# A change to a kernel

A Trainium2 kernel in raw Bass. Each change is traced through the code before it is run; then its result is given, and at the end why.

## The inputs

From the reference program:

~~~python
kernel_name = 'mk_adj_preln_d1_adj_r2_611691'
_drawn_inputs = setup_inputs
def setup_inputs(seed: int=0):
    np.random.seed(seed)
    _w = jnp.asarray
    def _rec_inputs():
        import jax
        import jax.numpy as jnp
        _gk = jax.random.key(seed)
        x = -0.0002928 + 1 * jax.random.normal(jax.random.fold_in(_gk, 1), (8192, 256), jnp.float32)
        _w = (1.0 + jnp.arange(8192, dtype=jnp.float32)) ** (-0.5)
        _w = _w / _w.mean()
        _pij = jnp.clip(0.00195312 * _w[:, None] * _w[None, :], 0.0, 1.0)
        _a = jax.random.uniform(jax.random.fold_in(_gk, 2), (8192, 8192)) < _pij
        adj = _a.astype(jnp.int32)
        return (x, adj)
    x, adj = _rec_inputs()
    def _L0_gnn_setup():
        import jax, jax.numpy as jnp
        import numpy as np
        N = 4096
        IN_F = 256
        OUT_F = 256
        ALPHA = 0.2
        key = jax.random.key(seed)
        k1, k2, k3, k4, k5 = jax.random.split(key, 5)
        inp = jax.random.normal(k1, (N, IN_F), dtype=jnp.float32)
        adj = jax.random.randint(k2, (N, N), 0, 2, dtype=jnp.int32)
        W1 = jax.random.normal(k3, (IN_F, OUT_F), dtype=jnp.float32) * (1.0 / np.sqrt(IN_F))
        b1 = jnp.zeros((OUT_F,), dtype=jnp.float32)
        a = jax.random.normal(k4, (2 * OUT_F,), dtype=jnp.float32) * (1.0 / np.sqrt(2 * OUT_F))
        a1 = a[:OUT_F]
        a2 = a[OUT_F:]
        b2 = jnp.zeros((), dtype=jnp.float32)
        return {'inp': inp, 'adj': adj, 'W1': W1, 'b1': b1, 'a1': a1, 'a2': a2, 'b2': b2}
    _L0_gnn_all = _L0_gnn_setup()
    _L0_gnn_in = {k: v for k, v in _L0_gnn_all.items() if k in ('W1', 'b1', 'a1', 'a2', 'b2')}
    del _L0_gnn_all
    return {'x': x, 'adj': adj, 'L0_gnn_W1': _L0_gnn_in['W1'], 'L0_gnn_b1': _L0_gnn_in['b1'], 'L0_gnn_a1': _L0_gnn_in['a1'], 'L0_gnn_a2': _L0_gnn_in['a2'], 'L0_gnn_b2': _L0_gnn_in['b2']}
def setup_inputs(seed=0):
    import zlib
    import numpy as np
    out = dict(_drawn_inputs(seed))
    spreads = {'L0_gnn_b1': (0.0, 0.1)}
    factors = {'L0_gnn_a1': 28.883}
    for name, (base, spread) in spreads.items():
        noise = np.random.default_rng([zlib.crc32(name.encode()), seed]).standard_normal(out[name].shape)
        drawn = base * np.exp(spread * noise) if base else spread * noise
        out[name] = jnp.asarray(drawn.astype(out[name].dtype))
    for name, factor in factors.items():
        out[name] = (out[name] * factor).astype(out[name].dtype)
    return out
~~~

## The kernel

This version passes the check below. Parts that the changes do not touch are left out, as marked.

~~~python
from contextlib import ExitStack
import concourse.bass as bass
from concourse import mybir
F32 = mybir.dt.float32
F16 = mybir.dt.float16
F8 = mybir.dt.float8e4
I32 = mybir.dt.int32
U32 = mybir.dt.uint32
ALU = mybir.AluOpType
ACT = mybir.ActivationFunctionType
AX_X = mybir.AxisListType.X
RMAX = bass.bass_isa.ReduceOp.max
P = 128
QUADS = 4
R = P // QUADS
ALPHA = 0.2
EPS = 1e-5
PLUS, MINUS = 0, 1
HIGH, LOW = 0, 1
LOW_SCALE = 4096.0
TABLE_SHIFT = 8.0 * 0.6931471805599453
ROUND = 12582912.0
MIXED, ONE_PLUS, ONE_MINUS = 0, 1, 2
MARGIN = 2.0 ** -20
CREDIT = {"s_last": 4, "s_tlast": 4, "s_mlast": 2, "s_mfirst": 1, "s_sum": 2, "s_half": 1,
          "s_lo": 4, "s_pick": 2}
def adjacency_attention(nc, x, adj, w1, b1, a1, a2, b2, out):
    N, F = x.shape
    QN = N // QUADS
    CH = QN // R
    FD = F + 1
    FE = F + 2
    KK = F // P
    PACK = 4
    PB = QN // (R * PACK)
    TILES = N // P
    PAIRS = TILES // 2
    GX = 8
    GROUPS = CH // GX
    RING = 4
    TB = 4
    HG = 2 * TB
    x_rows = x.rearrange("(g n) f -> g n f", g=QUADS)
    adj_rows = adj.rearrange("n (q j) -> (n q) j", q=QUADS)
    ctx = ExitStack()
    with ctx:
        def sb(name, shape, dt):
            return ctx.enter_context(nc.sbuf_tensor(name, shape, dt))
        def sem(name):
            return ctx.enter_context(nc.semaphore(name))
        tables = sb("tables", [P, 2, CH, 2, FE], F16)
        h32 = tables[:, PLUS, :, :, :].rearrange("p m a f -> p m (a f)").bitcast(F32)
        early = tables[:, MINUS, :, :, :].rearrange("p m a f -> p (m a f)").bitcast(F32)
        xs = early[:, 0:2 * GX * F].rearrange("p (u k f) -> p u k f", u=2, k=GX)
        hn = early[:, 4096:4096 + RING * F].rearrange("p (k f) -> p k f", k=RING)
        hnT = early[:, 5120:5120 + RING * F].rearrange("p (k a i) -> p k a i", k=RING, a=KK)
# ... lines 57 to 63 left out
        is_hi = sorting[:, 2048:2048 + 2 * HG * TILES].rearrange("p (s k t) -> p s k t", s=2, k=HG)
        picked = sorting[:, 3072:3072 + 4 * HG * TILES].rearrange("p (s k v t) -> p s k v t", s=2, k=HG, v=2)
        spread = sorting[:, 5120:5120 + QN].rearrange("p (m c) -> p m c", c=R)
        tau = sb("tau", [P, 2, QN], F32)
        work = sb("work", [P, 6 * 1024], F32)
        workb = work[:, :].bitcast(F8)
        masks = workb[:, 0:4 * QN].rearrange("p (g w e) -> p g w e", g=QUADS, e=PACK)
        turned = workb[:, 4 * QN:12 * QN].rearrange("p (s b i e) -> p s b i e", s=2, b=PB, e=PACK)
        scaled = work[:, 0:4 * TB * F].rearrange("p (s c k f) -> p s c k f", s=2, c=2, k=TB)
        ident = work[:, 4096:4096 + P]
        pick = work[:, 4224:4224 + QUADS * P].rearrange("p (g q r) -> p g q r", g=QUADS, q=QUADS)
        quad_ones = work[:, 4736:4736 + P]
        eye32 = work[:, 4864:4864 + R]
        all_ones = work[:, 4896:4896 + P]
        lower = work[:, 5024:5024 + P]
        count = work[:, 5152:5152 + P]
        row_no = work[:, 5280:5280 + CH]
        st = sb("st", [P, 2, CH], F32)
        late = sb("late", [P, 4 * FD + 6 * F], F32)
        parts = late[:, 0:4 * FD].rearrange("p (b c f) -> p b c f", b=2, c=2)
        xt = late[:, 4 * FD:4 * FD + 2 * F].rearrange("p (b f) -> p b f", b=2)
# ... lines 85 to 129 left out
        base = sb("base", [P, 1], F32)
        jump = sb("jump", [P, 3], F32)
        ends_i = sb("ends_i", [P, 2], I32)
        psi = sb("psi", [P, 2, QUADS, TILES], F32)
        psi_now = sb("psi_now", [P, 2, QUADS], F32)
        adj_idx = sb("adj_idx", [P, QUADS, TILES], U32)
        row_idx = sb("row_idx", [P, TILES], U32)
        adj_idx_now = sb("adj_idx_now", [P, 2, QUADS], U32)
# ... lines 138 to 142 left out
        fac = sb("fac", [P, 2, CH], F32)
        fac_low = sb("fac_low", [P, 2, CH], F32)
# ... lines 145 to 147 left out
        acc = [[[ctx.enter_context(nc.psum_tensor(f"acc{b}{c}{a}", [P, 512], F32)) for a in range(2)]
                for c in range(2)] for b in range(2)]
        bank = [acc[b][c][a] for b in range(2) for c in range(2) for a in range(2)]
        ROWS, CUM, MEAN, PICK_ROW, PICK_PSI = 6, 7, 5, 4, 7
# ... lines 152 to 170 left out
        s_spread = sem("s_spread")
        s_bc = sem("s_bc")
        s_tau = sem("s_tau")
        s_onehot = sem("s_onehot")
        s_pick = sem("s_pick")
        s_slot = sem("s_slot")
        s_quads = sem("s_quads")
        s_idx = sem("s_idx")
        s_gam = sem("s_gam")
        s_gl = sem("s_gl")
        s_eb = sem("s_eb")
        s_exp = sem("s_exp")
        s_fac = sem("s_fac")
        s_scx = sem("s_scx")
        s_scy = sem("s_scy")
        s_hi = sem("s_hi")
        s_lo = sem("s_lo")
        s_adj = [sem(f"s_adj{g}") for g in range(QUADS)]
        s_first = sem("s_first")
        s_last = sem("s_last")
# ... lines 191 to 203 left out
        s_half = sem("s_half")
# ... lines 205 to 207 left out
        s_dve = sem("s_dve")
        def wait_alone(eng, semaphore, value):
            eng.wait_ge(semaphore, value)
            eng.sem_inc(s_passed, 1)
        def list_ends(eng):
            eng.wait_ge(s_lists, 1)
            return [eng.value_load(ends_i[0:1, k:k + 1], min_val=0, max_val=TILES) for k in range(2)]
        def by_kind(eng, T, lists, make):
            with eng.If(T < lists[0]):
                make(ONE_PLUS)
            with eng.Else():
                with eng.If(T < lists[1]):
                    make(ONE_MINUS)
                with eng.Else():
                    make(MIXED)
        block = ctx.enter_context(nc.Block())
        @block.sync
        def _(sp):
            for k in range(GX):
                sp.dma_start(xs[:, 0, k, :], x_rows[:, k * R:(k + 1) * R, :]).then_inc(s_x[0][k], 16)
            sp.dma_start(w1_sb[:, :, 0:F], w1.rearrange("(a k) f -> k a f", a=KK)).then_inc(s_const, 16)
            sp.dma_start(a_bc[:, 0, :], a1.rearrange("(o f) -> o f", o=1).broadcast_to((P, F))).then_inc(s_const, 16)
            sp.dma_start(a_bc[:, 1, :], a2.rearrange("(o f) -> o f", o=1).broadcast_to((P, F))).then_inc(s_const, 16)
            sp.dma_start(b_bc[:, 0:F], b1.rearrange("(o f) -> o f", o=1).broadcast_to((P, F))).then_inc(s_const, 16)
            sp.dma_start(b2_bc[:, :], b2.rearrange("(o f) -> o f", o=1).broadcast_to((P, 1))).then_inc(s_const, 16)
            def load_group(u, half_, m0, after):
                for k in range(GX):
                    if after is not None:
                        sp.wait_ge(s_norm, after + k)
                    sp.dma_start(xs[:, half_, k, :], x_rows[:, bass.ds(m0 + k * R, R), :]).then_inc(s_x[half_][k], 16)
            load_group(1, 1, GX * R, None)
            with sp.Fori(1, GROUPS // 2) as v:
                for o in range(2):
                    load_group(None, o, v * (2 * GX * R) + o * GX * R, v * (2 * GX) + ((o - 2) * GX + 1))
        @block.gpsimd
        def _(pool):
            step = [0]
            def done(ins):
                step[0] += 1
                ins.then_inc(s_eye, 1)
                pool.wait_ge(s_eye, step[0])
# ... lines 249 to 266 left out
            done(nc.gpsimd.memset(hsum, 0.0))
            pool.wait_ge(s_h, 1)
            nc.gpsimd.tensor_tensor(hsum, hsum, h32[:, 0, 0:F], ALU.add).then_inc(s_hs, 1)
            with pool.Fori(1, CH) as m:
                pool.wait_ge(s_h, m + 1)
                pool.wait_ge(s_hs, m)
                nc.gpsimd.tensor_tensor(hsum, hsum, h32[:, m, 0:F], ALU.add).then_inc(s_hs, 1)
            pool.wait_ge(s_ends, 1)
            nc.gpsimd.partition_all_reduce(span[:, :], ends[:, :], P, RMAX).then_inc(s_span, 1)
            pool.wait_ge(s_fac, 1)
            with pool.Fori(0, CH // HG) as v:
                for o in range(2):
                    pool.wait_ge(s_lo, v * 4 + (2 * o - 2 + CREDIT["s_lo"]))
                    nc.gpsimd.tensor_tensor(
                        scaled[:, o, MINUS, :, :], h32[:, bass.ds(v * HG + o * TB, TB), 0:F],
                        fac_low[:, MINUS, bass.ds(v * HG + o * TB, TB)].rearrange("p (k i) -> p k i", i=1)
                        .broadcast_to((P, TB, F)), ALU.mult).then_inc(s_scy, 1)
            pool.wait_ge(s_idx, 1)
            def set_out(T, b, x_too, out_too, G):
                if not isinstance(G, int) or G > 1:
                    wait_alone(pool, s_xt[b], G * 16 - 16)
                if not isinstance(G, int) or G + b > 2:
                    wait_alone(pool, s_out[1 - b], G * 16 + (b * 16 - 32))
                last = nc.gpsimd.tensor_copy(adj_idx_now[:, b, :], adj_idx[:, :, bass.ds(T, 1)].rearrange("p g o -> p (g o)"))
                last.then_inc(s_ic, 1)
                if x_too:
                    nc.gpsimd.tensor_copy(x_idx_now[:, b:b + 1], row_idx[:, bass.ds(T - 2, 1)]).then_inc(s_ic, 1)
                else:
                    pool.sem_inc(s_ic, 1)
                if out_too:
                    nc.gpsimd.tensor_copy(out_idx_now[:, 1 - b:2 - b], row_idx[:, bass.ds(T - 3, 1)]).then_inc(s_ic, 1)
                else:
                    pool.sem_inc(s_ic, 1)
                wait_alone(pool, s_ic, T * 3 + 3)
# ... lines 301 to 306 left out
            def load_x(b):
                nc.gpsimd.indirect_dma_start(xt[:, b, :], None, x,
                                             bass.IndirectOffsetOnAxis(ap=x_idx_now[:, b:b + 1], axis=0))\
                  .then_inc(s_xt[b], 16)
            def store(S, b):
                wait_alone(pool, s_ot, S + 1)
                nc.gpsimd.indirect_dma_start(out, bass.IndirectOffsetOnAxis(ap=out_idx_now[:, b:b + 1], axis=0),
                                             ot[:, b, :], None)\
                  .then_inc(s_out[b], 16)
            def pair(G, with_x, with_out):
                for b in range(2):
                    T = G * 2 + b
                    set_out(T, b, with_x, with_out[b], G)
                    load_adj(T, b)
                    if with_x:
                        load_x(b)
                    if with_out[b]:
                        store(T - 3, 1 - b)
# ... lines 325 to 344 left out
        def _(act):
            act.wait_ge(s_dve, 1)
            def deviation(h):
                nc.scalar.activation(sd[:, h, :], mv[:, h, :, 1], ACT.Sqrt, bias=eps_col[:, :]).then_inc(s_sd, 1)
# ... lines 349 to 354 left out
            def group(m, h, nth, use, final):
# ... lines 356 to 367 left out
                copy_turned(m, GX - 1)
            act.wait_ge(s_var, 1)
            deviation(0)
            group(0, 0, 1, 1, False)
# ... lines 372 to 376 left out
            group(CH - GX, 1, GROUPS, GROUPS // 2, True)
            act.wait_ge(s_eb, 1)
            nc.scalar.activation(fac[:, PLUS, :], st[:, 1, :], ACT.Exp, bias=ebias[:, 0:1])
            nc.scalar.activation(fac[:, MINUS, :], st[:, 1, :], ACT.Exp, bias=ebias[:, 1:2], scale=ALPHA).then_inc(s_exp, 1)
            act.wait_ge(s_bc, 1)
            for q in range(QN // 512):
                nc.scalar.activation(tau[:, PLUS, 512 * q:512 * q + 512], bank[q][:, :], ACT.Copy)
                last = nc.scalar.activation(tau[:, MINUS, 512 * q:512 * q + 512], bank[q][:, :], ACT.Identity, scale=-1.0,
                                            bias=all_ones[:, 0:1])
            last.then_inc(s_tau, 1)
            act.wait_ge(s_fac, 1)
            with act.Fori(0, CH // HG) as v:
                for o in range(2):
                    act.wait_ge(s_lo, v * 4 + (2 * o - 2 + CREDIT["s_lo"]))
                    for k in range(TB):
                        last = nc.scalar.activation(scaled[:, o, PLUS, k, :], h32[:, v * HG + (o * TB + k), 0:F], ACT.Copy,
                                                    scale=fac_low[:, PLUS, bass.ds(v * HG + (o * TB + k), 1)])
                    last.then_inc(s_scx, 1)
                    act.wait_ge(s_scy, v * 2 + (o + 1))
                    nc.scalar.activation(tables[:, MINUS, bass.ds(v * HG + o * TB, TB), HIGH, 0:F], scaled[:, o, MINUS, :, :],
                                         ACT.Copy, scale=1.0 / LOW_SCALE).then_inc(s_hi, 1)
                    act.wait_ge(s_scx, v * 2 + (o + 1))
                    nc.scalar.activation(tables[:, PLUS, bass.ds(v * HG + o * TB, TB), HIGH, 0:F], scaled[:, o, PLUS, :, :],
                                         ACT.Copy, scale=1.0 / LOW_SCALE).then_inc(s_hi, 1)
            act.wait_ge(s_lo, 2 * (CH // TB) + CREDIT["s_lo"])
            for c in range(2):
                last = nc.scalar.activation(tables[:, c, :, HIGH, F], fac[:, c, :], ACT.Copy)
            last.then_inc(s_hi, 1)
            act.wait_ge(s_slot, 2)
            nc.scalar.activation(gamma[:, :], z[:, :], ACT.Exp, scale=-(1.0 - ALPHA)).then_inc(s_gam, 1)
            lists = list_ends(act)
            act.wait_ge(s_gam, 1)
            def tile(T, b, what):
                act.wait_ge(s_mlast, T + (1 + CREDIT["s_mlast"]))
                act.wait_ge(s_sum, T + (CREDIT["s_sum"] - 1))
                first = nc.scalar.activation(parts[:, b, 0, :], acc[b][0][HIGH][:, 0:FD], ACT.Copy)
                if what == MIXED:
                    nc.scalar.activation(parts[:, b, 1, :], acc[b][1][HIGH][:, 0:FD], ACT.Copy,
                                         scale=gamma[:, bass.ds(T, 1)]).then_inc(s_copy, 1)
                else:
                    first.then_inc(s_copy, 1)
                act.wait_ge(s_num, T + 1)
                act.wait_ge(s_half, T + CREDIT["s_half"])
                nc.scalar.activation(ex, parts[:, b, 0, 0:F], ACT.Exp, scale=rden[:, :])
                nc.scalar.activation(pos, parts[:, b, 0, 0:F], ACT.Relu, scale=rden[:, :]).then_inc(s_elu, 1)
            with act.Fori(0, PAIRS) as G:
                for b in range(2):
                    by_kind(act, G * 2 + b, lists, lambda what: tile(G * 2 + b, b, what))
        @block.vector
        def _(dve):
            chain = [0]
            def link(ins):
                chain[0] += 1
                ins.then_inc(s_dve, 1)
                dve.wait_ge(s_dve, chain[0])
            for name, semaphore in (("s_last", s_last), ("s_tlast", s_tlast), ("s_sum", s_sum),
                                    ("s_half", s_half), ("s_lo", s_lo)):
                dve.sem_inc(semaphore, CREDIT[name])
            link(nc.vector.memset(eps_col[:, :], EPS))
            link(nc.vector.memset(zero[:, :], 0.0))
            def statistics(h, use, n0):
                for k in range(GX):
                    dve.wait_ge(s_x[h][k], use * 16)
                    nc.vector.bn_stats(stats[:, h, k, :], xs[:, h, k, :]).then_inc(s_dve, 1)
                wait_alone(dve, s_dve, n0 + GX)
                for k in range(GX):
                    last = nc.vector.bn_aggr(mv[:, h, k, :], stats[:, h, k, :])
                    last.then_inc(s_var if k == GX - 1 else s_dve, 1)
            def scale_and_shift(h, nth, n0):
                dve.wait_ge(s_sd, nth)
                nc.vector.reciprocal(rstd[:, h, :], sd[:, h, :]).then_inc(s_dve, 1)
                dve.wait_ge(s_dve, n0 + 2 * GX)
                nc.vector.scalar_tensor_tensor(out=shift[:, h, :], in0=mv[:, h, :, 0], scalar=-1.0, in1=rstd[:, h, :],
                                               op0=ALU.mult, op1=ALU.mult).then_inc(s_rs, 1)
            def store_h(m, k):
                dve.wait_ge(s_hp, m + (k + 1))
                nc.vector.tensor_tensor(h32[:, m + k, 0:FE], bank[RING + k % RING][:, 0:FE], b_bc, ALU.add).then_inc(s_h, 1)
# ... lines 454 to 497 left out
            def threshold(dst, src, tmp):
                link(nc.vector.tensor_scalar(dst, src, span[:, 0:1], k2[:, :], ALU.add, ALU.mult))
                link(nc.vector.tensor_scalar(tmp, dst, -0.125, 0.625, ALU.max, ALU.min))
                link(nc.vector.tensor_scalar(dst, tmp, 1.25, -1.0, ALU.add, ALU.add))
# ... lines 502 to 547 left out
                                                op0=ALU.mult, op1=ALU.add))
            dve.wait_ge(s_mean, 1)
            link(nc.vector.tensor_scalar(hmean[:, :], bank[MEAN][:, 0:F], 1.0 / N, None, ALU.mult))
            E0 = chain[0]
            def rows_to_slots(v, o, j):
                m0 = v * (2 * HG) + o * HG
                wait_alone(dve, s_pick, j + (CREDIT["s_pick"] - 1))
                nc.vector.tensor_tensor(
                    is_lo[:, o, :, :], slot[:, 3, bass.ds(m0, HG)].rearrange("p (k i) -> p k i", i=1).broadcast_to((P, HG, P)),
                    count.rearrange("p (k i) -> p k i", k=1).broadcast_to((P, HG, P)), ALU.is_equal)
                nc.vector.tensor_tensor(
                    is_hi[:, o, :, :], slot[:, 2, bass.ds(m0, HG)].rearrange("p (k i) -> p k i", i=1).broadcast_to((P, HG, TILES)),
                    count[:, 0:TILES].rearrange("p (k i) -> p k i", k=1).broadcast_to((P, HG, TILES)), ALU.is_equal)\
                  .then_inc(s_dve, 1)
                dve.wait_ge(s_dve, j + (E0 + 1))
                nc.vector.tensor_tensor(
                    picked[:, o, :, 0, :], is_hi[:, o, :, :],
                    row_no[:, bass.ds(m0, HG)].rearrange("p (k i) -> p k i", i=1).broadcast_to((P, HG, TILES)), ALU.mult)
                nc.vector.tensor_tensor(
                    picked[:, o, :, 1, :], is_hi[:, o, :, :],
                    st[:, 0, bass.ds(m0, HG)].rearrange("p (k i) -> p k i", i=1).broadcast_to((P, HG, TILES)), ALU.mult)\
                  .then_inc(s_onehot, 1)
            def table_low(m0, o, j):
                for c, order in ((MINUS, 1), (PLUS, 2)):
                    dve.wait_ge(s_hi, j * 2 + order)
                    nc.vector.scalar_tensor_tensor(out=tables[:, c, bass.ds(m0, TB), LOW, 0:F],
                                                   in0=tables[:, c, bass.ds(m0, TB), HIGH, 0:F], scalar=-LOW_SCALE,
                                                   in1=scaled[:, o, c, :, :], op0=ALU.mult, op1=ALU.add).then_inc(s_lo, 1)
            with dve.Fori(0, CH // (2 * HG)) as v:
                for o in range(2):
                    rows_to_slots(v, o, v * 2 + o)
                    for p in range(2):
                        table_low(v * (2 * HG) + (o * HG + p * TB), p, v * 4 + (2 * o + p))
            chain[0] = E0 + CH // HG
            dve.wait_ge(s_pick, CH // HG + CREDIT["s_pick"])
            nc.vector.tensor_copy(row_s[:, :, :], bank[ROWS][:, 0:2 * TILES].rearrange("p (v t) -> p v t", v=2))\
              .then_inc(s_slot, 1)
# ... lines 585 to 587 left out
            nc.vector.tensor_scalar(adj_idx[:, :, :], bank[PICK_ROW][:, 0:QUADS * TILES].rearrange("p (g t) -> p g t", g=QUADS),
                                    float(QUADS), quad[:, :], ALU.mult, ALU.add).then_inc(s_idx, 1)
            threshold(row_psi[:, :], row_s[:, 1, :], tmp_t[:, :])
            nc.vector.tensor_scalar(z[:, :], row_s[:, 1, :], span[:, 0:1], 0.0, ALU.add, ALU.max).then_inc(s_slot, 1)
            dve.wait_ge(s_quads, 2)
            psi_q = bank[PICK_PSI][:, 0:QUADS * TILES].rearrange("p (g t) -> p g t", g=QUADS)
            link(nc.vector.tensor_scalar(psi[:, PLUS, :, :], psi_q, 1.0, None, ALU.mult))
            link(nc.vector.tensor_scalar(psi[:, MINUS, :, :], psi_q, -1.0, 1.0, ALU.mult, ALU.add))
            dve.wait_ge(s_hi, 2 * (CH // TB) + 1)
            for c in range(2):
                last = nc.vector.scalar_tensor_tensor(out=tables[:, c, :, LOW, F], in0=tables[:, c, :, HIGH, F],
                                                      scalar=-LOW_SCALE, in1=fac_low[:, c, :], op0=ALU.mult, op1=ALU.add)
            last.then_inc(s_lo, 1)
            dve.wait_ge(s_gam, 1)
            nc.vector.tensor_scalar(gamma_low[:, :], gamma[:, :], 1.0 / LOW_SCALE, None, ALU.mult).then_inc(s_gl, 1)
            dve.wait_ge(s_gl, 1)
            lists = list_ends(dve)
            dve.wait_ge(s_tau, 1)
            def make_masks(T, g, what, c):
# ... lines 607 to 611 left out
                else:
                    wait_alone(dve, s_tfirst, T * 4 + (g + 1))
                if what == MIXED:
                    nc.vector.scalar_tensor_tensor(out=dst, in0=src, scalar=psi_now[:, c, g:g + 1],
                                                   in1=tau[:, c, :].rearrange("p (e w) -> p e w", e=PACK), op0=ALU.min,
                                                   op1=ALU.is_gt if c == PLUS else ALU.is_ge, saturate=False)\
                      .then_inc(s_first if c == PLUS else s_last, 1)
                else:
                    nc.vector.tensor_scalar(dst, src, 0, None, ALU.is_gt, saturate=False).then_inc(s_last, 1)
            def turn(T, b, g, what, c):
                early_class = what == MIXED and c == PLUS
                if g == 0:
                    if early_class:
                        with dve.If(lists[1] < T):
                            wait_alone(dve, s_mfirst, T + CREDIT["s_mfirst"])
                        with dve.Else():
                            wait_alone(dve, s_mlast, T + CREDIT["s_mlast"])
                    elif what == MIXED:
                        dve.wait_ge(s_mlast, T + CREDIT["s_mlast"])
                    else:
                        dve.wait_ge(s_mlast, T + (CREDIT["s_mlast"] - 1))
                if early_class:
                    dve.wait_ge(s_first, T * 4 + (g + 1))
                else:
                    dve.wait_ge(s_last, T * 4 + (g + 1 + CREDIT["s_last"]))
                where = c if what == MIXED else b
                nc.vector.transpose(
                    turned[:, where, :, R * g:R * g + R, :].rearrange("p b r e -> p b (r e)").bitcast(U32),
                    masks[:, g, :, :].rearrange("p (b c) e -> p b (c e)", b=PB).bitcast(U32))\
                  .then_inc(s_tfirst if early_class else s_tlast, 1)
# ... lines 642 to 674 left out
            def tile(T, b, nth, what):
                first = isinstance(nth, int) and nth == 0
                def sum_before():
                    if not first and what == MIXED:
                        with dve.If(T < lists[1] + 2):
                            tile_sum(T - 2, b, ONE_PLUS)
                        with dve.Else():
                            tile_sum(T - 2, b, MIXED)
                    elif not first:
                        tile_sum(T - 2, b, what)
                c = PLUS if what == ONE_PLUS else MINUS
                if what == MIXED:
                    dve.wait_ge(s_last, T * 4 + CREDIT["s_last"])
                    nc.vector.tensor_copy(psi_now[:, :, :], psi[:, :, :, bass.ds(T, 1)].rearrange("p c g o -> p c (g o)"))\
                      .then_inc(s_psi, 1)
                    dve.wait_ge(s_psi, T + 1)
                    for g in range(QUADS):
                        make_masks(T, g, what, PLUS)
                        if g:
                            turn(T, b, g - 1, what, PLUS)
                    sum_before()
                    turn(T, b, QUADS - 1, what, PLUS)
                else:
                    dve.sem_inc(s_psi, 1)
                    dve.sem_inc(s_first, QUADS)
                    dve.sem_inc(s_tfirst, QUADS)
                make_masks(T, 0, what, c)
                make_masks(T, 1, what, c)
                turn(T, b, 0, what, c)
                make_masks(T, 2, what, c)
                turn(T, b, 1, what, c)
                make_masks(T, 3, what, c)
                turn(T, b, 2, what, c)
                if what != MIXED:
                    sum_before()
                turn(T, b, 3, what, c)
                if not first:
                    numerator(T - 2, b)
                    result(T - 2, b, nth)
            def pair(G):
                for b in range(2):
                    by_kind(dve, G * 2 + b, lists, lambda what: tile(G * 2 + b, b, G, what))
            pair(0)
            pair(1)
            with dve.Fori(2, PAIRS) as G:
                pair(G)
            for b in range(2):
                S = TILES - 2 + b
# ... lines 723 to 729 left out
        def _(pe):
            for name, semaphore in (("s_mlast", s_mlast), ("s_mfirst", s_mfirst), ("s_pick", s_pick)):
                pe.sem_inc(semaphore, CREDIT[name])
            pe.wait_ge(s_eye, 2)
            def turn_chunk(m, k):
# ... lines 735 to 758 left out
            pe.wait_ge(s_eye, 3 + 5 * QUADS + 3)
            pe.wait_ge(s_hs, CH)
            nc.tensor.matmul(bank[MEAN][:, 0:F], all_ones, hsum, start=True, stop=True).then_inc(s_mean, 1)
            pe.wait_ge(s_kind, 1)
            nc.tensor.matmul(bank[CUM][:, 0:3 * CH], lower, kind[:, :, :].rearrange("p k m -> p (k m)"), start=True, stop=True)
            nc.tensor.matmul(bank[CUM][:, 3 * CH:6 * CH], all_ones, kind[:, :, :].rearrange("p k m -> p (k m)"),
                             start=True, stop=True).then_inc(s_cum, 1)
            pe.wait_ge(s_spread, 1)
            for q in range(QN // 512):
                last = nc.tensor.matmul(bank[q][:, :], quad_ones,
                                        spread[:, 16 * q:16 * q + 16, :].rearrange("p m c -> p (m c)"), start=True, stop=True)
            last.then_inc(s_bc, 1)
            def take(o, j, start, stop):
                pe.wait_ge(s_onehot, j + 1)
                for k in range(HG):
                    last = nc.tensor.matmul(bank[ROWS][:, 0:2 * TILES], is_lo[:, o, k, :],
                                            picked[:, o, k, :, :].rearrange("p v t -> p (v t)"),
                                            start=start and k == 0, stop=stop and k == HG - 1)
                last.then_inc(s_pick, 1)
            for j in range(CH // HG):
                take(j % 2, j, j == 0, j == CH // HG - 1)
            for v, where in ((0, PICK_ROW), (1, PICK_PSI)):
                pe.wait_ge(s_slot, v + 1)
                for g in range(QUADS):
                    last = nc.tensor.matmul(bank[where][:, g * TILES:(g + 1) * TILES],
                                            pick[:, g, :, :].rearrange("p q r -> p (q r)"),
                                            row_s[:, 0, :] if v == 0 else row_psi[:, :], start=True, stop=True)
                last.then_inc(s_quads, 1)
            pe.wait_ge(s_lo, 2 * (CH // TB) + 1 + CREDIT["s_lo"])
            pe.wait_ge(s_gl, 1)
            pe.wait_ge(s_tau, 1)
            lists = list_ends(pe)
            def product(b, where, slot_, c, semaphore):
                for m in range(CH):
                    for a in range(2):
                        last = nc.tensor.matmul(acc[b][where][a][:, 0:FD], turned[:, slot_, m % PB, :, m // PB],
                                                tables[:, c, m, a, 0:FD], start=(m == 0), stop=(m == CH - 1))
                last.then_inc(semaphore, 1)
            def tile(T, b, what):
                pe.wait_ge(s_sum, T + (CREDIT["s_sum"] - 1))
                if what == MIXED:
                    wait_alone(pe, s_tfirst, T * 4 + 4)
                    product(b, 0, PLUS, PLUS, s_mfirst)
                    wait_alone(pe, s_tlast, T * 4 + (4 + CREDIT["s_tlast"]))
                    product(b, 1, MINUS, MINUS, s_mlast)
                else:
                    wait_alone(pe, s_tlast, T * 4 + (4 + CREDIT["s_tlast"]))
                    product(b, 0, b, PLUS if what == ONE_PLUS else MINUS, s_mlast)
                    pe.sem_inc(s_mfirst, 1)
            with pe.Fori(0, PAIRS) as G:
                for b in range(2):
                    by_kind(pe, G * 2 + b, lists, lambda what: tile(G * 2 + b, b, what))
def kernel(x, adj, L0_gnn_W1, L0_gnn_b1, L0_gnn_a1, L0_gnn_a2, L0_gnn_b2):
    import numpy as _np
    import concourse.bacc as _bacc
    from concourse import mybir as _mybir
    from concourse.bass_utils import run_bass_kernel_spmd as _run
    nc = _bacc.Bacc("TRN2", target_bir_lowering=False, num_devices=1, dynamic_dma_scratch_size=4096)
    given = {"x": x, "adj": adj, "w1": L0_gnn_W1, "b1": L0_gnn_b1, "a1": L0_gnn_a1, "a2": L0_gnn_a2, "b2": L0_gnn_b2}
    arrays, args = {}, []
    for name, value in given.items():
        a = _np.ascontiguousarray(value)
        if name == "b2":
            a = a.reshape(1)
        arrays[f"in_{name}"] = a
        args.append(nc.dram_tensor(f"in_{name}", a.shape, _mybir.dt.from_np(a.dtype), kind="ExternalInput").ap())
    out = nc.dram_tensor("out", given["x"].shape, F32, kind="ExternalOutput").ap()
    adjacency_attention(nc, *args, out)
    r = _run(nc, [arrays], core_ids=[0])
    return r.results[0]["out"]
~~~

## The check

Each version is built for the chip and then run in the instruction-level simulator with its race detector on. The run must end, and the outputs must be finite and agree with the reference within bounds. A version can fail by a data race, a semaphore race, a deadlock, NaN or inf, wrong values, a read of memory that it has not written, or a refusal by the build. The simulator fills memory that was never written with NaN and refuses most reads of bytes that still belong to an earlier tile.

## Change 1, to the kernel above

~~~diff
--- before.py
+++ after.py
@@ -23,7 +23,7 @@
 MIXED, ONE_PLUS, ONE_MINUS = 0, 1, 2
 MARGIN = 2.0 ** -20
 CREDIT = {"s_last": 4, "s_tlast": 4, "s_mlast": 2, "s_mfirst": 1, "s_sum": 2, "s_half": 1,
-          "s_lo": 4, "s_pick": 2}
+          "s_low": 2, "s_pick": 2}
 def adjacency_attention(nc, x, adj, w1, b1, a1, a2, b2, out):
     N, F = x.shape
     QN = N // QUADS
@@ -40,6 +40,8 @@
     RING = 4
     TB = 4
     HG = 2 * TB
+    STEPS = CH // TB
+    SORT = CH // HG
     x_rows = x.rearrange("(g n) f -> g n f", g=QUADS)
     adj_rows = adj.rearrange("n (q j) -> (n q) j", q=QUADS)
     ctx = ExitStack()
@@ -49,8 +51,8 @@
         def sem(name):
             return ctx.enter_context(nc.semaphore(name))
         tables = sb("tables", [P, 2, CH, 2, FE], F16)
-        h32 = tables[:, PLUS, :, :, :].rearrange("p m a f -> p m (a f)").bitcast(F32)
-        early = tables[:, MINUS, :, :, :].rearrange("p m a f -> p (m a f)").bitcast(F32)
+        h32 = tables[:, MINUS, :, :, :].rearrange("p m a f -> p m (a f)").bitcast(F32)
+        early = tables[:, PLUS, :, :, :].rearrange("p m a f -> p (m a f)").bitcast(F32)
         xs = early[:, 0:2 * GX * F].rearrange("p (u k f) -> p u k f", u=2, k=GX)
         hn = early[:, 4096:4096 + RING * F].rearrange("p (k f) -> p k f", k=RING)
         hnT = early[:, 5120:5120 + RING * F].rearrange("p (k a i) -> p k a i", k=RING, a=KK)
@@ -64,12 +66,11 @@
         is_hi = sorting[:, 2048:2048 + 2 * HG * TILES].rearrange("p (s k t) -> p s k t", s=2, k=HG)
         picked = sorting[:, 3072:3072 + 4 * HG * TILES].rearrange("p (s k v t) -> p s k v t", s=2, k=HG, v=2)
         spread = sorting[:, 5120:5120 + QN].rearrange("p (m c) -> p m c", c=R)
-        tau = sb("tau", [P, 2, QN], F32)
+        tau = sb("tau", [P, QN], F32)
         work = sb("work", [P, 6 * 1024], F32)
         workb = work[:, :].bitcast(F8)
         masks = workb[:, 0:4 * QN].rearrange("p (g w e) -> p g w e", g=QUADS, e=PACK)
         turned = workb[:, 4 * QN:12 * QN].rearrange("p (s b i e) -> p s b i e", s=2, b=PB, e=PACK)
-        scaled = work[:, 0:4 * TB * F].rearrange("p (s c k f) -> p s c k f", s=2, c=2, k=TB)
         ident = work[:, 4096:4096 + P]
         pick = work[:, 4224:4224 + QUADS * P].rearrange("p (g q r) -> p g q r", g=QUADS, q=QUADS)
         quad_ones = work[:, 4736:4736 + P]
@@ -78,6 +79,7 @@
         lower = work[:, 5024:5024 + P]
         count = work[:, 5152:5152 + P]
         row_no = work[:, 5280:5280 + CH]
+        scaled = sb("scaled", [P, 2, TB, FD], F32)
         st = sb("st", [P, 2, CH], F32)
         late = sb("late", [P, 4 * FD + 6 * F], F32)
         parts = late[:, 0:4 * FD].rearrange("p (b c f) -> p b c f", b=2, c=2)
@@ -130,8 +132,8 @@
         base = sb("base", [P, 1], F32)
         jump = sb("jump", [P, 3], F32)
         ends_i = sb("ends_i", [P, 2], I32)
-        psi = sb("psi", [P, 2, QUADS, TILES], F32)
-        psi_now = sb("psi_now", [P, 2, QUADS], F32)
+        psi = sb("psi", [P, QUADS, TILES], F32)
+        psi_now = sb("psi_now", [P, QUADS], F32)
         adj_idx = sb("adj_idx", [P, QUADS, TILES], U32)
         row_idx = sb("row_idx", [P, TILES], U32)
         adj_idx_now = sb("adj_idx_now", [P, 2, QUADS], U32)
@@ -171,7 +173,9 @@
         s_spread = sem("s_spread")
         s_bc = sem("s_bc")
         s_tau = sem("s_tau")
+        s_hot = sem("s_hot")
         s_onehot = sem("s_onehot")
+        s_hots = sem("s_hots")
         s_pick = sem("s_pick")
         s_slot = sem("s_slot")
         s_quads = sem("s_quads")
@@ -181,10 +185,10 @@
         s_eb = sem("s_eb")
         s_exp = sem("s_exp")
         s_fac = sem("s_fac")
-        s_scx = sem("s_scx")
-        s_scy = sem("s_scy")
+        s_sca = sem("s_sca")
+        s_scp = sem("s_scp")
         s_hi = sem("s_hi")
-        s_lo = sem("s_lo")
+        s_low = sem("s_low")
         s_adj = [sem(f"s_adj{g}") for g in range(QUADS)]
         s_first = sem("s_first")
         s_last = sem("s_last")
@@ -273,14 +277,27 @@
                 nc.gpsimd.tensor_tensor(hsum, hsum, h32[:, m, 0:F], ALU.add).then_inc(s_hs, 1)
             pool.wait_ge(s_ends, 1)
             nc.gpsimd.partition_all_reduce(span[:, :], ends[:, :], P, RMAX).then_inc(s_span, 1)
+            def with_s(v, o):
+                pool.wait_ge(s_hot, v * 2 + (o + 1))
+                nc.gpsimd.tensor_tensor(
+                    picked[:, o, :, 1, :], is_hi[:, o, :, :],
+                    st[:, 0, bass.ds(v * (2 * HG) + o * HG, HG)].rearrange("p (k i) -> p k i", i=1)
+                    .broadcast_to((P, HG, TILES)), ALU.mult).then_inc(s_hots, 1)
+            def scale(v):
+                m0 = v * HG + TB
+                pool.wait_ge(s_low, v * 2 + CREDIT["s_low"])
+                nc.gpsimd.tensor_tensor(
+                    scaled[:, 1, :, 0:F], h32[:, bass.ds(m0, TB), 0:F],
+                    fac_low[:, PLUS, bass.ds(m0, TB)].rearrange("p (k i) -> p k i", i=1).broadcast_to((P, TB, F)),
+                    ALU.mult)
+                nc.gpsimd.tensor_copy(scaled[:, 1, :, F], fac_low[:, PLUS, bass.ds(m0, TB)]).then_inc(s_scp, 1)
             pool.wait_ge(s_fac, 1)
-            with pool.Fori(0, CH // HG) as v:
-                for o in range(2):
-                    pool.wait_ge(s_lo, v * 4 + (2 * o - 2 + CREDIT["s_lo"]))
-                    nc.gpsimd.tensor_tensor(
-                        scaled[:, o, MINUS, :, :], h32[:, bass.ds(v * HG + o * TB, TB), 0:F],
-                        fac_low[:, MINUS, bass.ds(v * HG + o * TB, TB)].rearrange("p (k i) -> p k i", i=1)
-                        .broadcast_to((P, TB, F)), ALU.mult).then_inc(s_scy, 1)
+            with pool.Fori(0, SORT // 2) as v:
+                with_s(v, 0)
+                scale(v)
+                with_s(v, 1)
+            with pool.Fori(SORT // 2, STEPS // 2) as v:
+                scale(v)
             pool.wait_ge(s_idx, 1)
             def set_out(T, b, x_too, out_too, G):
                 if not isinstance(G, int) or G > 1:
@@ -380,28 +397,27 @@
             nc.scalar.activation(fac[:, MINUS, :], st[:, 1, :], ACT.Exp, bias=ebias[:, 1:2], scale=ALPHA).then_inc(s_exp, 1)
             act.wait_ge(s_bc, 1)
             for q in range(QN // 512):
-                nc.scalar.activation(tau[:, PLUS, 512 * q:512 * q + 512], bank[q][:, :], ACT.Copy)
-                last = nc.scalar.activation(tau[:, MINUS, 512 * q:512 * q + 512], bank[q][:, :], ACT.Identity, scale=-1.0,
-                                            bias=all_ones[:, 0:1])
+                last = nc.scalar.activation(tau[:, 512 * q:512 * q + 512], bank[q][:, :], ACT.Copy)
             last.then_inc(s_tau, 1)
+            def scale(c, j, m0, o, nth):
+                act.wait_ge(s_low, j + (CREDIT["s_low"] - 1))
+                for k in range(TB):
+                    nc.scalar.activation(scaled[:, o, k, 0:F], h32[:, m0 + k, 0:F], ACT.Copy,
+                                         scale=fac_low[:, c, bass.ds(m0 + k, 1)])
+                nc.scalar.activation(scaled[:, o, :, F], fac_low[:, c, bass.ds(m0, TB)], ACT.Copy).then_inc(s_sca, 1)
+                act.wait_ge(s_sca, nth)
+            def high(c, m0, o):
+                nc.scalar.activation(tables[:, c, bass.ds(m0, TB), HIGH, 0:FD], scaled[:, o, :, :],
+                                     ACT.Copy, scale=1.0 / LOW_SCALE).then_inc(s_hi, 1)
+            def y_step(v, o):
+                scale(MINUS, v * 2 + (STEPS + o), v * HG + o * TB, o, v * 2 + (STEPS // 2 + o + 1))
+                high(MINUS, v * HG + o * TB, o)
             act.wait_ge(s_fac, 1)
-            with act.Fori(0, CH // HG) as v:
-                for o in range(2):
-                    act.wait_ge(s_lo, v * 4 + (2 * o - 2 + CREDIT["s_lo"]))
-                    for k in range(TB):
-                        last = nc.scalar.activation(scaled[:, o, PLUS, k, :], h32[:, v * HG + (o * TB + k), 0:F], ACT.Copy,
-                                                    scale=fac_low[:, PLUS, bass.ds(v * HG + (o * TB + k), 1)])
-                    last.then_inc(s_scx, 1)
-                    act.wait_ge(s_scy, v * 2 + (o + 1))
-                    nc.scalar.activation(tables[:, MINUS, bass.ds(v * HG + o * TB, TB), HIGH, 0:F], scaled[:, o, MINUS, :, :],
-                                         ACT.Copy, scale=1.0 / LOW_SCALE).then_inc(s_hi, 1)
-                    act.wait_ge(s_scx, v * 2 + (o + 1))
-                    nc.scalar.activation(tables[:, PLUS, bass.ds(v * HG + o * TB, TB), HIGH, 0:F], scaled[:, o, PLUS, :, :],
-                                         ACT.Copy, scale=1.0 / LOW_SCALE).then_inc(s_hi, 1)
-            act.wait_ge(s_lo, 2 * (CH // TB) + CREDIT["s_lo"])
-            for c in range(2):
-                last = nc.scalar.activation(tables[:, c, :, HIGH, F], fac[:, c, :], ACT.Copy)
-            last.then_inc(s_hi, 1)
+            with act.Fori(0, STEPS // 2) as v:
+                scale(PLUS, v * 2, v * HG, 0, v + 1)
+                high(PLUS, v * HG, 0)
+                act.wait_ge(s_scp, v + 1)
+                high(PLUS, v * HG + TB, 1)
             act.wait_ge(s_slot, 2)
             nc.scalar.activation(gamma[:, :], z[:, :], ACT.Exp, scale=-(1.0 - ALPHA)).then_inc(s_gam, 1)
             lists = list_ends(act)
@@ -419,9 +435,23 @@
                 act.wait_ge(s_half, T + CREDIT["s_half"])
                 nc.scalar.activation(ex, parts[:, b, 0, 0:F], ACT.Exp, scale=rden[:, :])
                 nc.scalar.activation(pos, parts[:, b, 0, 0:F], ACT.Relu, scale=rden[:, :]).then_inc(s_elu, 1)
-            with act.Fori(0, PAIRS) as G:
+            def pair(G):
                 for b in range(2):
                     by_kind(act, G * 2 + b, lists, lambda what: tile(G * 2 + b, b, what))
+            with act.If(lists[0] < STEPS):
+                with act.Fori(0, STEPS // 2) as v:
+                    for o in range(2):
+                        y_step(v, o)
+                with act.Fori(0, STEPS // 2) as G:
+                    pair(G)
+            with act.Else():
+                with act.Fori(0, STEPS // 2) as G:
+                    for o in range(2):
+                        y_step(G, o)
+                    for b in range(2):
+                        tile(G * 2 + b, b, ONE_PLUS)
+            with act.Fori(STEPS // 2, PAIRS) as G:
+                pair(G)
         @block.vector
         def _(dve):
             chain = [0]
@@ -430,7 +460,7 @@
                 ins.then_inc(s_dve, 1)
                 dve.wait_ge(s_dve, chain[0])
             for name, semaphore in (("s_last", s_last), ("s_tlast", s_tlast), ("s_sum", s_sum),
-                                    ("s_half", s_half), ("s_lo", s_lo)):
+                                    ("s_half", s_half), ("s_low", s_low)):
                 dve.sem_inc(semaphore, CREDIT[name])
             link(nc.vector.memset(eps_col[:, :], EPS))
             link(nc.vector.memset(zero[:, :], 0.0))
@@ -548,7 +578,6 @@
                                                 op0=ALU.mult, op1=ALU.add))
             dve.wait_ge(s_mean, 1)
             link(nc.vector.tensor_scalar(hmean[:, :], bank[MEAN][:, 0:F], 1.0 / N, None, ALU.mult))
-            E0 = chain[0]
             def rows_to_slots(v, o, j):
                 m0 = v * (2 * HG) + o * HG
                 wait_alone(dve, s_pick, j + (CREDIT["s_pick"] - 1))
@@ -558,27 +587,22 @@
                 nc.vector.tensor_tensor(
                     is_hi[:, o, :, :], slot[:, 2, bass.ds(m0, HG)].rearrange("p (k i) -> p k i", i=1).broadcast_to((P, HG, TILES)),
                     count[:, 0:TILES].rearrange("p (k i) -> p k i", k=1).broadcast_to((P, HG, TILES)), ALU.is_equal)\
-                  .then_inc(s_dve, 1)
-                dve.wait_ge(s_dve, j + (E0 + 1))
+                  .then_inc(s_hot, 1)
+                dve.wait_ge(s_hot, j + 1)
                 nc.vector.tensor_tensor(
                     picked[:, o, :, 0, :], is_hi[:, o, :, :],
-                    row_no[:, bass.ds(m0, HG)].rearrange("p (k i) -> p k i", i=1).broadcast_to((P, HG, TILES)), ALU.mult)
-                nc.vector.tensor_tensor(
-                    picked[:, o, :, 1, :], is_hi[:, o, :, :],
-                    st[:, 0, bass.ds(m0, HG)].rearrange("p (k i) -> p k i", i=1).broadcast_to((P, HG, TILES)), ALU.mult)\
+                    row_no[:, bass.ds(m0, HG)].rearrange("p (k i) -> p k i", i=1).broadcast_to((P, HG, TILES)), ALU.mult)\
                   .then_inc(s_onehot, 1)
-            def table_low(m0, o, j):
-                for c, order in ((MINUS, 1), (PLUS, 2)):
-                    dve.wait_ge(s_hi, j * 2 + order)
-                    nc.vector.scalar_tensor_tensor(out=tables[:, c, bass.ds(m0, TB), LOW, 0:F],
-                                                   in0=tables[:, c, bass.ds(m0, TB), HIGH, 0:F], scalar=-LOW_SCALE,
-                                                   in1=scaled[:, o, c, :, :], op0=ALU.mult, op1=ALU.add).then_inc(s_lo, 1)
-            with dve.Fori(0, CH // (2 * HG)) as v:
+            def table_low(c, v, o, j):
+                m0 = v * HG + o * TB
+                dve.wait_ge(s_hi, j + 1)
+                nc.vector.scalar_tensor_tensor(out=tables[:, c, bass.ds(m0, TB), LOW, 0:FD],
+                                               in0=tables[:, c, bass.ds(m0, TB), HIGH, 0:FD], scalar=-LOW_SCALE,
+                                               in1=scaled[:, o, :, :], op0=ALU.mult, op1=ALU.add).then_inc(s_low, 1)
+            with dve.Fori(0, SORT // 2) as v:
                 for o in range(2):
                     rows_to_slots(v, o, v * 2 + o)
-                    for p in range(2):
-                        table_low(v * (2 * HG) + (o * HG + p * TB), p, v * 4 + (2 * o + p))
-            chain[0] = E0 + CH // HG
+                    table_low(PLUS, v, o, v * 2 + o)
             dve.wait_ge(s_pick, CH // HG + CREDIT["s_pick"])
             nc.vector.tensor_copy(row_s[:, :, :], bank[ROWS][:, 0:2 * TILES].rearrange("p (v t) -> p v t", v=2))\
               .then_inc(s_slot, 1)
@@ -591,13 +615,10 @@
             nc.vector.tensor_scalar(z[:, :], row_s[:, 1, :], span[:, 0:1], 0.0, ALU.add, ALU.max).then_inc(s_slot, 1)
             dve.wait_ge(s_quads, 2)
             psi_q = bank[PICK_PSI][:, 0:QUADS * TILES].rearrange("p (g t) -> p g t", g=QUADS)
-            link(nc.vector.tensor_scalar(psi[:, PLUS, :, :], psi_q, 1.0, None, ALU.mult))
-            link(nc.vector.tensor_scalar(psi[:, MINUS, :, :], psi_q, -1.0, 1.0, ALU.mult, ALU.add))
-            dve.wait_ge(s_hi, 2 * (CH // TB) + 1)
-            for c in range(2):
-                last = nc.vector.scalar_tensor_tensor(out=tables[:, c, :, LOW, F], in0=tables[:, c, :, HIGH, F],
-                                                      scalar=-LOW_SCALE, in1=fac_low[:, c, :], op0=ALU.mult, op1=ALU.add)
-            last.then_inc(s_lo, 1)
+            link(nc.vector.tensor_scalar(psi[:, :, :], psi_q, 1.0, None, ALU.mult))
+            with dve.Fori(SORT // 2, STEPS // 2) as v:
+                for o in range(2):
+                    table_low(PLUS, v, o, v * 2 + o)
             dve.wait_ge(s_gam, 1)
             nc.vector.tensor_scalar(gamma_low[:, :], gamma[:, :], 1.0 / LOW_SCALE, None, ALU.mult).then_inc(s_gl, 1)
             dve.wait_ge(s_gl, 1)
@@ -612,10 +633,13 @@
                 else:
                     wait_alone(dve, s_tfirst, T * 4 + (g + 1))
                 if what == MIXED:
-                    nc.vector.scalar_tensor_tensor(out=dst, in0=src, scalar=psi_now[:, c, g:g + 1],
-                                                   in1=tau[:, c, :].rearrange("p (e w) -> p e w", e=PACK), op0=ALU.min,
-                                                   op1=ALU.is_gt if c == PLUS else ALU.is_ge, saturate=False)\
-                      .then_inc(s_first if c == PLUS else s_last, 1)
+                    if c == PLUS:
+                        nc.vector.scalar_tensor_tensor(out=dst, in0=src, scalar=psi_now[:, g:g + 1],
+                                                       in1=tau[:, :].rearrange("p (e w) -> p e w", e=PACK), op0=ALU.min,
+                                                       op1=ALU.is_gt, saturate=False).then_inc(s_first, 1)
+                    else:
+                        nc.vector.scalar_tensor_tensor(out=dst, in0=src, scalar=0.0, in1=dst, op0=ALU.is_gt,
+                                                       op1=ALU.subtract, saturate=False).then_inc(s_last, 1)
                 else:
                     nc.vector.tensor_scalar(dst, src, 0, None, ALU.is_gt, saturate=False).then_inc(s_last, 1)
             def turn(T, b, g, what, c):
@@ -685,7 +709,7 @@
                 c = PLUS if what == ONE_PLUS else MINUS
                 if what == MIXED:
                     dve.wait_ge(s_last, T * 4 + CREDIT["s_last"])
-                    nc.vector.tensor_copy(psi_now[:, :, :], psi[:, :, :, bass.ds(T, 1)].rearrange("p c g o -> p c (g o)"))\
+                    nc.vector.tensor_copy(psi_now[:, :], psi[:, :, bass.ds(T, 1)].rearrange("p g o -> p (g o)"))\
                       .then_inc(s_psi, 1)
                     dve.wait_ge(s_psi, T + 1)
                     for g in range(QUADS):
@@ -714,9 +738,27 @@
             def pair(G):
                 for b in range(2):
                     by_kind(dve, G * 2 + b, lists, lambda what: tile(G * 2 + b, b, G, what))
-            pair(0)
-            pair(1)
-            with dve.Fori(2, PAIRS) as G:
+            with dve.If(lists[0] < STEPS):
+                with dve.Fori(0, STEPS // 2) as v:
+                    for o in range(2):
+                        table_low(MINUS, v, o, v * 2 + (STEPS + o))
+                pair(0)
+                pair(1)
+                with dve.Fori(2, STEPS // 2) as G:
+                    pair(G)
+            with dve.Else():
+                for b in range(2):
+                    tile(b, b, 0, ONE_PLUS)
+                def pair_and_y(G):
+                    for b in range(2):
+                        tile(G * 2 + b, b, G, ONE_PLUS)
+                        table_low(MINUS, G - 1, b, G * 2 + (STEPS - 2 + b))
+                pair_and_y(1)
+                with dve.Fori(2, STEPS // 2) as G:
+                    pair_and_y(G)
+                for b in range(2):
+                    table_low(MINUS, STEPS // 2 - 1, b, 2 * STEPS - 2 + b)
+            with dve.Fori(STEPS // 2, PAIRS) as G:
                 pair(G)
             for b in range(2):
                 S = TILES - 2 + b
@@ -770,6 +812,7 @@
             last.then_inc(s_bc, 1)
             def take(o, j, start, stop):
                 pe.wait_ge(s_onehot, j + 1)
+                pe.wait_ge(s_hots, j + 1)
                 for k in range(HG):
                     last = nc.tensor.matmul(bank[ROWS][:, 0:2 * TILES], is_lo[:, o, k, :],
                                             picked[:, o, k, :, :].rearrange("p v t -> p (v t)"),
@@ -784,7 +827,7 @@
                                             pick[:, g, :, :].rearrange("p q r -> p (q r)"),
                                             row_s[:, 0, :] if v == 0 else row_psi[:, :], start=True, stop=True)
                 last.then_inc(s_quads, 1)
-            pe.wait_ge(s_lo, 2 * (CH // TB) + 1 + CREDIT["s_lo"])
+            pe.wait_ge(s_low, STEPS + CREDIT["s_low"])
             pe.wait_ge(s_gl, 1)
             pe.wait_ge(s_tau, 1)
             lists = list_ends(pe)
@@ -805,9 +848,20 @@
                     wait_alone(pe, s_tlast, T * 4 + (4 + CREDIT["s_tlast"]))
                     product(b, 0, b, PLUS if what == ONE_PLUS else MINUS, s_mlast)
                     pe.sem_inc(s_mfirst, 1)
-            with pe.Fori(0, PAIRS) as G:
+            def pair(G):
                 for b in range(2):
                     by_kind(pe, G * 2 + b, lists, lambda what: tile(G * 2 + b, b, what))
+            with pe.If(lists[0] < STEPS):
+                wait_alone(pe, s_low, 2 * STEPS + CREDIT["s_low"])
+                with pe.Fori(0, STEPS // 2) as G:
+                    pair(G)
+            with pe.Else():
+                with pe.Fori(0, STEPS // 2) as G:
+                    for b in range(2):
+                        tile(G * 2 + b, b, ONE_PLUS)
+            wait_alone(pe, s_low, 2 * STEPS + CREDIT["s_low"])
+            with pe.Fori(STEPS // 2, PAIRS) as G:
+                pair(G)
 def kernel(x, adj, L0_gnn_W1, L0_gnn_b1, L0_gnn_a1, L0_gnn_a2, L0_gnn_b2):
     import numpy as _np
     import concourse.bacc as _bacc
~~~

### Trace

1. Hunks in order.
- CREDIT: `s_lo` 4 becomes `s_low` 2.
- STEPS = 64/4 = 16, SORT = 64/8 = 8.
- `h32` moves to the MINUS half of `tables`, `early` to the PLUS half.
- `tau`, `psi` and `psi_now` lose the class axis. `scaled` leaves `work` and becomes [P,2,4,257].
- New semaphores s_hot, s_hots, s_sca, s_scp, s_low.
- Pool makes `picked[...,1,:]` and the odd PLUS steps of `scaled`.
- ACT scales the even PLUS steps and all MINUS steps, writing columns 0:FD.
- DVE has `table_low` per class, and the mixed MINUS mask by subtraction.
- ACT, DVE and PE branch on `lists[0] < STEPS`; `take` also waits on s_hots.

2. Space per partition. `scaled` adds 2·4·257·4 = 8224 bytes. `tau` gives back 8192, `psi` 1024, `psi_now` 16. The net is 1008 bytes less.

3. What lies under `scaled`, `masks` and `turned`? `masks` is work f32 0..2047 and `turned` is 2048..6143. The old `scaled` shared 0..4095, so MINUS steps during tiles would have collided; the new tensor does not. `turned` slot 1 still covers `pick`, `quad_ones`, `lower` and `count`. DVE passes `dve.wait_ge(s_quads, 2)` and `dve.wait_ge(s_tau, 1)` before any tile. PE issues the s_quads matmuls after those that read `lower`, and the Trainium skill states that matmuls complete in program order.

4. The sort handshake. For j=0, DVE needs s_pick ≥ 1 (credit 2), writes `is_lo` and `is_hi`, raises s_hot to 1, then writes `picked[...,0,:]`. Pool waits s_hot ≥ 1 and writes `picked[...,1,:]`. PE's take 0 waits s_onehot ≥ 1 and s_hots ≥ 1. For j=2 on the same slot, DVE needs s_pick ≥ 3, so take 0 has ended, and take 0 waited for Pool's read of `is_hi`. Pool's rewrite follows s_hot ≥ 3, hence take 0 as well. j=7 needs s_pick ≥ 8, six takes, so take 5 is done. Both halves are ordered.

5. `chain[0]` is no longer reset. The eight increments that forced the reset went to s_dve; they now go to s_hot. The next `link` therefore continues from the unchanged count, so deleting E0 is consistent with the printed lines.

6. PLUS steps, slot reuse. Step 0: ACT needs s_low ≥ 1 with credit 2, so it passes. Pool's v=0 needs 2, so it passes. Step 2: ACT needs 3, so step 0's low is done, and that low waited for s_hi 1. Pool's v=1 needs 4, so steps 0 and 1 are done. Last, v=7: ACT needs 15 (13 lows, through step 12), Pool needs 16 (14 lows, through step 13). Each slot's previous reader has ended. ACT's `act.wait_ge(s_sca, nth)` counts 1..8, and s_scp counts 1..8.

7. Pool puts s_scp on the column copy only. Does that cover the multiply before it? The Trainium skill's GPSIMD engine reference warns that consecutive Pool instructions are no barrier between cores, but each core starts N+1 after its share of N, and completion joins all eight. The two instructions write different bytes of the same partitions and the copy does not read the product. ACT reads only after the join, so the multiply is covered.

8. Is there a cycle among Pool, DVE, ACT and PE? Middle trip v=2: Pool `with_s(2,0)` needs s_hot 5, from DVE's j=4, which needs s_pick 5 (take 2, Pool's `with_s(1,0)`). Then `scale(2)` needs s_low 6, four lows, which DVE did in v=0,1. DVE's step 4 low needs s_hi 5, from ACT alone; step 5 needs s_hi 6, after s_scp 3. Everything points backward. After v=3 DVE does the slot work before lows 8..15; ACT and Pool merely wait at slot capacity, and PE's s_quads needs neither one's PLUS steps 8..15.

9. In-place MINUS tables. `y_step` reads h32 rows m0..m0+3, waits s_sca (9, 10, ... 24), then writes HIGH over those rows; DVE writes LOW after s_hi 17..32. Of the other readers of h32, Pool's PLUS multiplies are closed by ACT's s_scp 8 before phase two, and ACT's own by s_sca. Rows of later steps are untouched. Step 17 reuses Pool's slot 1 and needs s_low 18, all 16 PLUS lows. The `early` half is first written after s_fac, as its former half was; other uses in the left-out lines stay unseen.

10. Column F. `scaled[...,F]` takes fac_low, HIGH becomes fac_low/4096 and LOW is fac_low − 4096·HIGH: the old arithmetic if fac_low is 4096·fac, whose defining line is left out. Writers are ACT for slot 0 and MINUS, Pool for PLUS slot 1; `high` reads all 257 columns after both.

11. Mixed MINUS mask: `(src > 0) - dst`. Does dst still hold the PLUS mask of the same tile and g? PLUS writes raise s_first, `turn` waits for s_first, and MINUS waits `s_tfirst, T * 4 + (g + 1)`, so the write and the transpose read are complete, while the next PLUS write belongs to the next tile. dst's view is in left-out lines. PLUS is 1 only where min(adj, psi) > tau; `threshold` yields 0.125..0.875, so adj = 0 gives 0 − 0. The result is 0 or 1, the complement that is_ge on 1 − psi and 1 − tau gave. The operands are SBUF tensors and the output keeps `saturate=False`.

12. `psi_now` reuse: the next copy waits s_last T·4+4, after MINUS masks that follow PLUS ones. Closed.

13. Branch with lists[0] ≥ 16. ACT G=0 does steps 16 and 17 (s_low 17, 18), then tiles 0, 1. ACT tile 0 needs DVE's numerator in DVE tile 2, which precedes low 16; ACT tile 1 needs DVE tile 3. ACT G=1 needs s_low 19 and 20: lows 16 and 17, in DVE's `pair_and_y(1)` after tiles 2 and 3. DVE tile 4 then needs ACT's copy of tile 2, after those steps. At G=7 ACT needs 31 and 32: lows 28 and 29, after tiles 14 and 15. The final two lows need s_hi 31, 32, raised at the start of ACT's G=7. No cycle; the bodies of `numerator`, `result` and `tile_sum` are left out.

14. Branch with lists[0] < 16: ACT and DVE finish all MINUS steps, and PE waits s_low 34, before any tile. In both branches a MINUS product follows s_low ≥ 34.

15. PE's shorter wait, s_low ≥ 18: bank 7 is read by DVE's psi link and banks 4..6 earlier, all before lows 8..15, and banks 0..3 by ACT before s_tau. PE also waits s_gl, later on DVE. Accumulators are safe.

16. Weighing. No fault emerges. The riskiest access is ACT's HIGH write over h32 while tiles run; `act.wait_ge(s_scp, v + 1)` and `act.wait_ge(s_sca, nth)` close it, and PE's `wait_alone(pe, s_low, 2 * STEPS + CREDIT["s_low"])` closes its later read. The remaining risk is in left-out lines. The forecast is that the version passes.

Verdict before the run: it passes the check (chance of passing: 86 in 100).

### Result

The version passed the check.

## Why change 1 passed

A near version failed with a data race:

~~~text
RaceCondition: Single-core race (core 0)
WRITE(scaled) without proper synchronization with prior op READ(scaled) which is DVE instruction #270, but this WRITE is only synchronized with DVE instructions through #268.
Prior Instruction I-2484 : DVE TensorScalarPtr out=[dt.float16@tables_set:R[DVE_tmp_2482][[66048, 128], [516, 4], [1, 257]]] in=[dt.float16@tables_set:R[DVE_tmp_2487][[66048, 128], [516, 4], [1, 257]], -4096, dt.float32@scaled_set:[[2056, 128], [1, 1028]]] op0=AluOpType.mult reverse0=False op1=AluOpType.add reverse1=False apply_transpose=False is_tensor_scalar_addr=False is_scalar_tensor_tensor=True is_tensor_tensor_scan=False negate_second_output=False  update:S[s_low]++1
[cut]
~~~

From that version to this one:

~~~diff
--- before.py
+++ after.py
@@ -24,5 +24,5 @@
 MARGIN = 2.0 ** -20
 CREDIT = {"s_last": 4, "s_tlast": 4, "s_mlast": 2, "s_mfirst": 1, "s_sum": 2, "s_half": 1,
-          "s_low": 3, "s_pick": 2}
+          "s_low": 2, "s_pick": 2}
 def adjacency_attention(nc, x, adj, w1, b1, a1, a2, b2, out):
     N, F = x.shape
@@ -286,5 +286,5 @@
             def scale(v):
                 m0 = v * HG + TB
-                pool.wait_ge(s_low, v * 2 + (CREDIT["s_low"] - 1))
+                pool.wait_ge(s_low, v * 2 + CREDIT["s_low"])
                 nc.gpsimd.tensor_tensor(
                     scaled[:, 1, :, 0:F], h32[:, bass.ds(m0, TB), 0:F],
@@ -401,5 +401,5 @@
             last.then_inc(s_tau, 1)
             def scale(c, j, m0, o, nth):
-                act.wait_ge(s_low, j + (CREDIT["s_low"] - 2))
+                act.wait_ge(s_low, j + (CREDIT["s_low"] - 1))
                 for k in range(TB):
                     nc.scalar.activation(scaled[:, o, k, 0:F], h32[:, m0 + k, 0:F], ACT.Copy,
~~~

The easiest place to break is the two-slot reuse of `scaled`. Step j overwrites what the `table_low` of step j-2 reads, so j-1 increments from `table_low` must have arrived first. The credit is 2. ACT's `act.wait_ge(s_low, j + (CREDIT["s_low"] - 1))` waits for j+1, which is j-1 lows. Pool's `pool.wait_ge(s_low, v * 2 + CREDIT["s_low"])`, at j = 2v+1, waits for 2v+2, which is 2v = j-1 lows. Both are exact.

In the near version the waited numbers are the same (3-2 = 1 on ACT, 3-1 = 2 on Pool), but the start credit is 3. One low fewer suffices: j-2 on ACT, 2v-1 on Pool. ACT's step 2 passes with no low done, while step 0's slot may still be being read.

The message agrees. The prior READ is a `table_low` on `scaled` with pattern `[[2056, 128], [1, 1028]]`, which is slot 0, and it updates `s_low`. The WRITE is ordered only through #268, not #270. The writer is not named; ACT's `scale` is likely, since only ACT writes slot 0. The deciding rule, that a rewrite must be ordered after the last read of the slot, comes from the message and the code.

On a chip. No chip run of this version is shown, and a pass in the simulator leaves that open.

The trace in hindsight. Step 6 decided it: it counted ACT at 1 low before step 2 and 13 before step 14, and Pool at 2 and 14, and the last low in each of ACT's counts is the read that the near version's extra credit leaves unordered. Step 9 carried the count over to step 17 (s_low 18, all 16 PLUS lows). Steps 5, 9, 10, 11 and 13 touch left-out lines (the chain between `link` calls, the early half, the definition of fac_low, dst's view, and `numerator`, `result` and `tile_sum`). The pass settles those doubts for the simulator on this input only; a branch of `lists[0] < STEPS` that the input does not take was not run.

To carry over. When a credit semaphore guards reuse of a ring of buffers, subtract the starting credit from each writer's wait and check that what remains covers the last reader of that slot; raising the credit while the waited numbers stay the same loosens every wait.
